# A change to a kernel

A Trainium2 kernel in raw Bass. Each change is traced through the code before it is run; then its result is given, and at the end why.

## The reference

~~~python
import numpy as np
import jax
import jax.numpy as jnp
def _softmax(x, axis=-1):
    return jax.nn.softmax(x, axis=axis)
def _gelu(x):
    return jax.nn.gelu(x, approximate=True)
def _silu(x):
    return jax.nn.silu(x)
def _sigmoid(x):
    return jax.nn.sigmoid(x)
def _layernorm(x, axis=-1, eps=1e-05):
    m = jnp.mean(x, axis=axis, keepdims=True)
    v = jnp.var(x, axis=axis, keepdims=True)
    return (x - m) / jnp.sqrt(v + eps)
def _scatter_add(tgt, idx, src, axis=0):
    return tgt.at[idx].add(src)
def _segment_sum(src, seg, n):
    return jax.ops.segment_sum(src, seg, n)
kernel_name = 'mk_adj_resnorm_d1_adj_r2_bf5a75'
def setup_inputs(seed: int=0):
    np.random.seed(seed)
    _w = jnp.asarray
    def _rec_inputs():
        import jax
        import jax.numpy as jnp
        _gk = jax.random.key(seed)
        x = -0.0002928 + 1 * jax.random.normal(jax.random.fold_in(_gk, 1), (8, 1024, 128), jnp.float32)
        _a = jax.random.bernoulli(jax.random.fold_in(_gk, 2), 0.0078125, (8, 1024, 1024))
        _a = jnp.logical_or(_a, jnp.swapaxes(_a, -1, -2))
        _a = jnp.logical_or(_a, jnp.eye(1024, dtype=bool))
        adj = _a.astype(jnp.int32)
        return (x, adj)
    x, adj = _rec_inputs()
    def _L0_gnn_setup():
        import jax, jax.numpy as jnp
        import numpy as np
        B, N, D_IN, D_OUT, R = (8, 1024, 128, 128, 4)
        key = jax.random.key(seed)
        k1, k2, k3, k4 = jax.random.split(key, 4)
        x = jax.random.normal(k1, (B, N, D_IN), dtype=jnp.float32)
        adj = jnp.zeros((1,), dtype=jnp.float32)
        relation = jax.random.randint(k2, (B, N, N), 0, R + 1, dtype=jnp.int32)
        weight = jax.random.normal(k3, (R, D_IN, D_OUT), dtype=jnp.float32) * 0.05
        bias = jax.random.normal(k4, (D_OUT,), dtype=jnp.float32) * 0.05
        return {'x': x, 'adj': adj, 'relation': relation, 'weight': weight, 'bias': bias}
    _L0_gnn_all = _L0_gnn_setup()
    _L0_gnn_in = {k: v for k, v in _L0_gnn_all.items() if k in ('adj', 'weight', 'bias')}
    del _L0_gnn_all
    return {'x': x, 'adj': adj, 'L0_gnn_adj': _L0_gnn_in['adj'], 'L0_gnn_weight': _L0_gnn_in['weight'], 'L0_gnn_bias': _L0_gnn_in['bias']}
def reference(x, adj, L0_gnn_adj, L0_gnn_weight, L0_gnn_bias):
    import jax
    import jax.numpy as jnp
    def _L0_gnn_ref(x, adj, relation, weight, bias):
        import jax, jax.numpy as jnp
        import numpy as np
        B, N, D_IN, D_OUT, R = (8, 1024, 128, 128, 4)
        rel_ids = jnp.arange(1, weight.shape[0] + 1, dtype=relation.dtype)
        masks = (relation[None] == rel_ids[:, None, None, None]).astype(x.dtype)
        h = jnp.einsum('rbnm,bmd->rbnd', masks, x)
        y = jnp.einsum('rbnd,rdo->bno', h, weight)
        return y + bias
    x = _layernorm(x + _L0_gnn_ref(x, L0_gnn_adj, adj, L0_gnn_weight, L0_gnn_bias), axis=-1)
    return x
_drawn_inputs = setup_inputs
def setup_inputs(seed=0):
    import zlib
    import numpy as np
    out = dict(_drawn_inputs(seed))
    spreads = {}
    factors = {'L0_gnn_bias': 2.706}
    for name, (base, spread) in spreads.items():
        noise = np.random.default_rng([zlib.crc32(name.encode()), seed]).standard_normal(out[name].shape)
        drawn = base * np.exp(spread * noise) if base else spread * noise
        out[name] = jnp.asarray(drawn.astype(out[name].dtype))
    for name, factor in factors.items():
        out[name] = (out[name] * factor).astype(out[name].dtype)
    return out
~~~

## The kernel

This version passes the check below. Parts that the changes do not touch are left out, as marked.

~~~python
from contextlib import ExitStack
import concourse.bass as bass
from concourse import mybir
P = 128
FP32 = mybir.dt.float32
BF16 = mybir.dt.bfloat16
FP16 = mybir.dt.float16
INT32 = mybir.dt.int32
UINT16 = mybir.dt.uint16
FP8 = mybir.dt.float8e4
ALU = mybir.AluOpType
ACT = mybir.ActivationFunctionType
AX = mybir.AxisListType
EPS = 1e-5
LEAST = 2.0 ** -3
MOST = 2.0 ** 15
NEAR = 2.0 ** -12
SLOPE = 4.25 ** 0.5
OFFSET = -SLOPE * (0.5 - NEAR)
MIDDLE = 17.0 / 16.0
class Group:
    def __init__(self, b, first, count, index, place):
        self.b, self.first, self.count, self.index, self.place = b, first, count, index, place
        self.bank = index % 2
        self.units = range(first, first + count)
        self.us = slice(first, first + count)
        self.cols = slice(first * P, (first + count) * P)
class Rows:
    def __init__(self, b, first, count, index):
        self.b, self.first, self.count, self.index = b, first, count, index
        self.units = range(first, first + count)
        self.us = slice(first, first + count)
def adj_resnorm_kernel(nc, x, adj, weight, bias, out):
    B, N, D = x.shape
    R = weight.shape[0]
    J = N // P
    EARLY = 1
    ROOM = 4
    HALF = J // 2
    PAIRS = J // 2
    GU = 4
    FIRST_PACKED = 8
    T_BANKS = 4
    ADJ_SLOTS = 3
    assert J == 8 and R > 1 and B >= 4 and D == P
    def step(b):
        return J
    def rows_of(tensor, b, first, count):
        S = step(b)
        view = tensor[b].rearrange("(k p s) d -> p k s d", p=P, s=S)
        k, s = divmod(first, S)
        if count >= S:
            return view[:, k:k + count // S, :, :]
        return view[:, k, s:s + count, :]
    def units_of(tile, b, first, count):
        part = tile[:, first:first + count, :]
        return part.rearrange("p (k s) d -> p k s d", s=step(b)) if count >= step(b) else part
    def split(b):
        return [(0, 4), (4, 2), (6, 1), (7, 1)] if b == B - 1 else [(0, 4), (4, 4)]
    groups = []
    for b in range(B):
        for place, (first, count) in enumerate(split(b)):
            groups.append(Group(b, first, count, len(groups), place))
    sets = [Rows(b, 0, J, b) for b in range(B - 1)] + [Rows(B - 1, 0, 4, B - 1), Rows(B - 1, 4, 4, B)]
    LAST = len(groups) - 4
    def last_group_of(b):
        return max(g.index for g in groups if g.b == b)
    def group_of(b, u):
        return [g.index for g in groups if g.b == b and u in g.units][0]
    def ends_batch(g):
        return g.index == last_group_of(g.b)
    def unit_no(b, u):
        return J * b + u
    def pair_no(b, k):
        return PAIRS * b + k
    def alone(b, u):
        return b < EARLY
    def packed(b, k):
        return pair_no(b, k) >= FIRST_PACKED
    turns = []
    for b in range(B):
        for u in range(J):
            if packed(b, u // 2) and u % 2 == 0:
                continue
            turns.append(unit_no(b, u))
    def turn_of(b, u):
        return [n for n, v in enumerate(turns) if v >= unit_no(b, u)][0]
    def bank_of(turn):
        return (turn - len(turns)) % T_BANKS
    def loads_of(b, k):
        return 16 * len([c for c in range(b % ADJ_SLOTS, b + 1, ADJ_SLOTS) if not alone(c, 2 * k)])
    def pairs_checked_by(g):
        first = [3, 5, 7, 10]
        if g.index < len(first):
            return first[g.index]
        return min(2 * g.index + 4, PAIRS * B - 2)
    ctx = ExitStack()
    with ctx:
        def sb(name, shape, dt):
            return ctx.enter_context(nc.sbuf_tensor(name, shape, dt))
        def pb(name, shape, dt):
            return ctx.enter_context(nc.psum_tensor(name, shape, dt))
        def sem(name):
            return ctx.enter_context(nc.semaphore(name))
        ident = sb("ident", [P, P], BF16)
        whole_ident = sb("whole_ident", [P, P], FP32)
        ones = sb("ones", [P, 1], FP32)
        row_of_ones = sb("row_of_ones", [1, P], FP32)
        bias_row = sb("bias_row", [1, D], FP32)
        offset = sb("offset", [P, 1], FP32)
        eps = sb("eps", [P, 1], FP32)
        bias_sb = sb("bias_sb", [P, D], FP32)
        w_sb = sb("w_sb", [P, R, D], FP32)
        adj_sb = sb("adj_sb", [P, ADJ_SLOTS, J, N], INT32)
        bytes_of = sb("bytes_of", [P, ROOM, N, 2], FP8)
        mask_t = sb("mask_t", [P, 2, J, N], BF16)
        x_sb = sb("x_sb", [P, B, J, D], FP32)
        x_hi = sb("x_hi", [P, 2, J, D], FP16)
        x_lo = sb("x_lo", [P, 2, J, D], FP16)
        row_max = sb("row_max", [P, B, J], FP32)
        h_all = sb("h_all", [P, R, GU * P], FP32)
        rows = x_sb
        stats = sb("stats", [P, J, 6], FP32)
        moments = sb("moments", [P, B, J, 2], FP32)
        std = sb("std", [P, J], FP32)
        first_guess = sb("first_guess", [P, J], FP32)
        once, twice = (sb(name, [P, J], FP32) for name in ("once", "twice"))
        sixteenth, product, better = (sb(name, [P, J], FP32) for name in ("sixteenth", "product", "better"))
        minus_mean = sb("minus_mean", [P, J], FP32)
        rstd = sb("rstd", [P, B, J], FP32)
# ... lines 131 to 134 left out
        found = sb("found", [P, 1], FP32)
        again = sb("again", [1, 1], INT32)
        ids_t = [pb(f"ids_t{n}", [P, J, P], BF16) for n in range(T_BANKS)]
        h_ps = [pb(f"h_ps{n}", [P, GU * P], FP32) for n in range(2)]
        y_ps = pb("y_ps", [P, GU, D], FP32)
        small = pb("small", [P, 4, J], FP32)
        guess, square, whole, inverse = (small[:, n, :] for n in range(4))
        mean, variance = moments[:, :, :, 0], moments[:, :, :, 1]
        def y_of(g):
            if g.index <= LAST:
                return y_ps
            return ids_t[g.index - LAST][:, :, :].bitcast(FP32).rearrange("p j q -> p (j q)").rearrange("p (n d) -> p n d", d=D)
        s_w = sem("weights_loaded")
        s_bias = sem("bias_loaded")
        s_spread = sem("bias_spread")
        s_biased = sem("bias_ready")
        s_unit = [[sem(f"unit_loaded{b}{u}") if alone(b, u) else None for u in range(J)] for b in range(B)]
        s_x = [sem(f"x_loaded{b}") for b in range(B)]
# ... lines 153 to 157 left out
        s_whole = sem("whole_ident_ready")
        s_const = sem("constants_ready")
        s_still = sem("zeros_ready")
        s_tr = sem("units_transposed")
        s_mask = sem("units_masked")
        s_check = sem("pairs_checked")
        s_hi0, s_lo0 = sem("half_of_first_hi_ready"), sem("half_of_first_lo_ready")
        s_hi = sem("hi_ready")
        s_lo = sem("lo_ready")
        s_rm = sem("row_maxima_ready")
        s_xb = sem("xb_ready")
        s_prod = sem("groups_multiplied")
        s_h = sem("h_copied")
        s_y = sem("groups_projected")
        s_sum = sem("groups_summed")
# ... lines 173 to 177 left out
        s_rstd_last, s_shift_last = sem("last_rstd_ready"), sem("last_shift_ready")
        s_norm = sem("rows_normalised")
        s_aside = sem("last_rows_normalised_by_act")
# ... lines 181 to 183 left out
        s_again = sem("again_ready")
# ... lines 185 to 200 left out
        def second_pass(engine, program):
            engine.wait_ge(s_again, 1)
            with engine.If(engine.value_load(again[0:1, 0:1], min_val=0, max_val=P) > 0):
                engine.drain()
                wait_for_stores(engine)
                engine.sem_inc(s_entered, 1)
                engine.wait_ge(s_entered, 5)
                program(engine)
# ... lines 209 to 282 left out
        def _(sp):
            def load_x(b):
                sp.dma_start(units_of(x_sb[:, b], b, 0, J), rows_of(x, b, 0, J)).then_inc(s_x[b], 16)
            def load_unit(b, u):
                sp.dma_start(adj_sb[:, b, u:u + 1, :], rows_of(adj, b, u, 1)).then_inc(s_unit[b][u], 16)
# ... lines 288 to 291 left out
            def load_adj(b, k):
                slot = b % ADJ_SLOTS
                if b >= ADJ_SLOTS:
                    free(b, k)
                sp.dma_start(units_of(adj_sb[:, slot], b, 2 * k, 2), rows_of(adj, b, 2 * k, 2)).then_inc(s_adj[slot][k], 16)
# ... lines 297 to 300 left out
            for u in range(1, J):
                load_unit(0, u)
                if u == GU:
                    sp.dma_start(w_sb[:, 0, :], weight[0]).then_inc(s_w, 16)
            load_x(1)
            for b in range(EARLY, B):
                for k in range(PAIRS):
                    load_adj(b, k)
                    if k == PAIRS - 1 and b + 1 < B:
                        load_x(b + 1)
            for r in sets:
                sp.wait_ge(s_norm, r.index + 1)
                if r.index >= B - 2:
                    sp.wait_ge(s_aside, r.index - (B - 3))
                if r.index == B:
                    sp.wait_ge(s_done, 1)
# ... lines 317 to 320 left out
        def _(pool):
# ... lines 322 to 327 left out
            def split_hi(b):
                pool.wait_ge(s_x[b], 16)
                pool.wait_ge(s_prod, last_group_of(b - 2) + 1)
                pool.wait_ge(s_rm, b - 1)
                nc.gpsimd.tensor_copy(x_hi[:, b % 2], x_sb[:, b]).then_inc(s_hi, 1)
            def split_lo(b):
                pool.wait_ge(s_hi, b + 1)
                if b >= 2:
                    pool.wait_ge(s_prod, last_group_of(b - 2) + 1)
                nc.gpsimd.tensor_tensor(x_lo[:, b % 2], x_sb[:, b], x_hi[:, b % 2],
                                        ALU.subtract).then_inc(s_lo, 1)
            def add_bias(b):
                pool.wait_ge(s_lo, b + 1)
                nc.gpsimd.tensor_tensor(x_sb[:, b], x_sb[:, b],
                                        bias_sb[:, :].unsqueeze(1).to_broadcast([P, J, D]),
                                        ALU.add).then_inc(s_xb, 1)
            s_six, s_gg, s_vgg, s_better, s_minus = (sem(n) for n in ("sixteenth_ready", "first_product", "second_product",
                                                                      "factor_ready", "minus_mean_ready"))
            def roots(r):
                slot = r.b
                pool.wait_ge(s_var, r.index + 1)
                nc.gpsimd.tensor_scalar(sixteenth[:, r.us], variance[:, slot, r.us], EPS, -1.0 / 16.0,
                                        ALU.add, ALU.mult).then_inc(s_six, 1)
# ... lines 351 to 367 left out
            def normalise(r, units):
                if r.index == B:
                    pool.wait_ge(s_shift_last, 1)
                else:
                    pool.wait_ge(s_shift, r.index + 1)
                slot = r.b
                for u in units:
                    last = nc.gpsimd.tensor_scalar(rows[:, slot, u, :], rows[:, slot, u, :], rstd[:, slot, u:u + 1],
                                                   shift[:, slot, u:u + 1], ALU.mult, ALU.add)
                last.then_inc(s_norm, 1)
            pool.wait_ge(s_biased, 1)
            add_bias(0)
            for b in range(B - 1):
                if b:
                    split_hi(b + 1)
                split_lo(b + 1)
                add_bias(b + 1)
                if b >= 1:
                    roots(sets[b - 1])
# ... lines 387 to 395 left out
        def _(act):
# ... lines 397 to 413 left out
            def split_hi(b, js, loaded, signal):
                act.wait_ge(loaded, 16)
                nc.scalar.activation(x_hi[:, b % 2, js], x_sb[:, b, js], ACT.Copy).then_inc(signal, 1)
            def copy_h(g):
                act.wait_ge(s_prod, g.index + 1)
                nc.scalar.activation(h_all[:, g.bank, 0:g.count * P], h_ps[g.bank][:, 0:g.count * P], ACT.Copy,
                                     scale=0.5).then_inc(s_h, 1)
            def root(r):
                act.wait_ge(s_var, r.index + 1)
                nc.scalar.activation(std[:, r.us], variance[:, r.b, r.us], ACT.Sqrt, scale=0.25,
                                     bias=eps[:, 0:1]).then_inc(s_std, 1)
            def normalise(r, units):
                if r.index == B:
                    act.wait_ge(s_shift_last, 1)
                else:
                    act.wait_ge(s_shift, r.index + 1)
                for u in units:
                    last = nc.scalar.activation(rows[:, r.b, u, :], rows[:, r.b, u, :], ACT.Identity,
                                                bias=shift[:, r.b, u:u + 1], scale=rstd[:, r.b, u:u + 1])
                return last
            act.dma_start(units_of(x_sb[:, 0], 0, 0, J), rows_of(x, 0, 0, J)).then_inc(s_x[0], 16)
            act.dma_start(bias_row[:, :], bias.rearrange("(a d) -> a d", a=1)).then_inc(s_bias, 16)
            act.preload_act_table(ACT.Sqrt)
            split_hi(0, slice(0, HALF), s_x[0], s_hi0)
            split_hi(0, slice(HALF, J), s_x[0], s_hi)
            act.wait_ge(s_const, 1)
            check(0, 0)
            act.wait_ge(s_spread, 1)
            nc.scalar.activation(bias_sb[:, :], y_ps[:, 0, :], ACT.Copy).then_inc(s_biased, 1)
            check(0, 1)
            check(0, 2)
# ... lines 445 to 449 left out
                        root(sets[g.b - 1])
                    if n == 0 and g.index == 1:
                        split_hi(1, slice(0, J), s_x[1], s_hi)
            a, c, e, d = groups[LAST:]
            full, ra, rb = sets[B - 2:]
            copy_h(groups[LAST - 1])
            for k in (c.first // 2, e.first // 2):
                check(a.b, k)
            copy_h(a)
            root(full)
            normalise(full, full.units[4:5])
            copy_h(c)
            normalise(full, full.units[5:6])
            copy_h(e)
            root(ra)
            normalise(full, full.units[6:7])
            copy_h(d)
            normalise(full, full.units[7:]).then_inc(s_aside, 1)
            root(rb)
            normalise(ra, ra.units[2:]).then_inc(s_aside, 1)
            normalise(rb, rb.units[1:2]).then_inc(s_aside, 1)
            second_pass(act, second_act)
        @block.tensor
        def _(pe):
            def next_bank(turn):
                if turn >= T_BANKS:
                    pe.wait_ge(s_mask, turns[turn - T_BANKS] + 1)
                return ids_t[bank_of(turn)]
            def transpose_unit(b, u):
                slot = b % ADJ_SLOTS
                if alone(b, u):
                    pe.wait_ge(s_unit[b][u], 16)
                else:
                    pe.wait_ge(s_adj[slot][u // 2], loads_of(b, u // 2))
                bank = next_bank(turn_of(b, u))
                words = adj_sb[:, slot, u, :].bitcast(BF16).rearrange("p (k q s t) -> p k s t q", q=P, s=step(b), t=2)
                for j in range(J):
                    last = nc.tensor.transpose(bank[:, j, :], words[:, j // step(b), j % step(b), 0, :], ident[:, :])
                last.then_inc(s_tr, 1)
            def transpose_pair(b, k):
                at = pair_no(b, k)
                pe.wait_ge(s_check, at + 1)
                bank = next_bank(turn_of(b, 2 * k))
                words = bytes_of[:, at % ROOM].bitcast(BF16)[:, :, 0].rearrange("p (k q s) -> p k s q", q=P, s=step(b))
                for j in range(J):
                    last = nc.tensor.transpose(bank[:, j, :], words[:, j // step(b), j % step(b), :], ident[:, :])
                last.then_inc(s_tr, 1)
            def products(g, units, part):
                if part is x_hi:
                    pe.wait_ge(s_mask, unit_no(g.b, units[-1]) + 1)
                    if g.index:
                        pe.wait_ge(s_hi, g.b + 1)
                    if g.index >= 2 and units[0] == g.first:
                        pe.wait_ge(s_h, g.index - 1)
                elif g.index:
                    pe.wait_ge(s_lo, g.b + 1)
                to = slice((units[0] - g.first) * P, (units[-1] + 1 - g.first) * P)
                cols = slice(units[0] * P, (units[-1] + 1) * P)
                for j in range(J):
                    if g.index == 0 and units[0] == 0 and j % HALF == 0:
                        pe.wait_ge(((s_hi0, s_hi) if part is x_hi else (s_lo0, s_lo))[j // HALF], 1)
                    last = nc.tensor.matmul(h_ps[g.bank][:, to], part[:, g.b % 2, j, :], mask_t[:, g.b % 2, j, cols],
                                            start=(j == 0 and part is x_hi), stop=(j == J - 1 and part is x_lo))
                if part is x_lo and units[-1] == g.units[-1]:
                    last.then_inc(s_prod, 1)
            def project(g):
                pe.wait_ge(s_h, g.index + 1)
                if g.index == 0:
                    pe.wait_ge(s_w, 16)
                    pe.wait_ge(s_biased, 1)
                elif g.index <= LAST:
                    pe.wait_ge(s_sum, g.index)
                for n in range(g.count):
                    last = nc.tensor.matmul(y_of(g)[:, n, :], h_all[:, g.bank, n * P:(n + 1) * P], w_sb[:, 0, :],
                                            start=g.index < len(groups) - 1, stop=True)
                last.then_inc(s_y, 1)
            def add_x(g):
                pe.wait_ge(s_whole, 1)
                pe.wait_ge(s_xb, g.b + 1)
                nc.tensor.matmul(y_of(g)[:, 0, :], whole_ident[:, :], x_sb[:, g.b, g.first, :], start=True, stop=False)
            def idle_turns(n, count=GU):
                for _ in range(n):
                    nc.tensor.matmul(h_ps[1][:, 0:count * P], mask_t[:, 1, 0, 0:P], mask_t[:, 1, 0, 0:count * P],
                                     start=True, stop=True)
            pe.wait_ge(s_still, 1)
            idle_turns(9)
            pe.wait_ge(s_ident, 1)
# ... lines 537 to 554 left out
            def step_by_two(g, units, b, k):
                if packed(b, k):
                    transpose_pair(b, k)
                    for part in (x_hi, x_lo):
                        products(g, units, part)
                elif (b, k) == (1, 0):
                    products(g, units, x_hi)
                    transpose_unit(b, 2 * k)
                    products(g, units, x_lo)
                    transpose_unit(b, 2 * k + 1)
                else:
                    transpose_unit(b, 2 * k)
                    products(g, units, x_hi)
                    transpose_unit(b, 2 * k + 1)
                    products(g, units, x_lo)
            for g in groups[1:LAST + 1]:
                n = groups[g.index + 1]
                step_by_two(g, g.units[:2], g.b, g.units[2] // 2)
                project(groups[g.index - 1])
                step_by_two(g, g.units[2:], n.b, n.first // 2)
            a, c, e, d = groups[LAST:]
            transpose_pair(e.b, e.first // 2)
            products(c, c.units, x_hi)
            project(a)
            products(c, c.units, x_lo)
            products(e, e.units, x_hi)
            products(e, e.units, x_lo)
            project(c)
            products(d, d.units, x_hi)
            products(d, d.units, x_lo)
            project(e)
            add_x(d)
            project(d)
            pe.wait_ge(s_found, 1)
            nc.tensor.matmul(ids_t[0][0:1, 0, 0:2].bitcast(FP32), found[:, :], ones[:, :],
                             start=True, stop=True).then_inc(s_count, 1)
            second_pass(pe, second_pe)
        @block.vector
        def _(dve):
# ... lines 594 to 596 left out
            def row_maxima(b):
                dve.wait_ge(s_hi, b + 1)
                nc.vector.tensor_reduce(row_max[:, b, :], x_hi[:, b % 2], AX.X, ALU.max,
                                        apply_absolute_value=True).then_inc(s_rm, 1)
            def mask_unit(b, u):
                turn = turn_of(b, u)
                dve.wait_ge(s_tr, turn + 1)
                if b >= 2:
                    dve.wait_ge(s_prod, group_of(b - 2, u) + 1)
                bit = 8 * (u % 2) if packed(b, u // 2) else 0
                nc.vector.tensor_scalar(mask_t[:, b % 2, :, u * P:(u + 1) * P].bitcast(UINT16),
                                        ids_t[bank_of(turn)][:, :, :].bitcast(UINT16), 1 << bit, 14 - bit,
                                        ALU.bitwise_and, ALU.logical_shift_left).then_inc(s_mask, 1)
            def sum_rows(g):
                dve.wait_ge(s_y, g.index + 1)
                dve.wait_ge(s_xb, g.b + 1)
                nc.vector.tensor_tensor(rows[:, g.b, g.us, :], y_of(g)[:, 0:g.count, :],
                                        x_sb[:, g.b, g.us, :], ALU.add).then_inc(s_sum, 1)
            def statistics(g):
                dve.wait_ge(s_sum, g.index + 1)
                for u in g.units:
                    last = nc.vector.bn_stats(stats[:, u, :], rows[:, g.b, u, :])
                last.then_inc(s_st, 1)
            def statistics_of_sum(g):
                dve.wait_ge(s_y, g.index + 1)
                nc.vector.bn_stats(stats[:, g.first, :], y_of(g)[:, 0, :]).then_inc(s_st, 1)
            def combine(r, g, units):
                dve.wait_ge(s_st, g.index + 1)
                for u in units:
                    last = nc.vector.bn_aggr(moments[:, r.b, u, :], stats[:, u, :])
                if units[-1] == r.units[-1]:
                    last.then_inc(s_var, 1)
            def offer_guess(r):
                dve.wait_ge(s_std, r.index + 1)
                if r.index:
                    dve.wait_ge(s_rstd, r.index)
                nc.vector.reciprocal(first_guess[:, r.us], std[:, r.us]).then_inc(s_guess, 1)
            def invert(r):
                dve.wait_ge(s_std, r.index + 1)
                nc.vector.reciprocal(guess[:, r.us], std[:, r.us]).then_inc(s_n[0], 1)
            def times_guess(r):
                dve.wait_ge(s_n[0], 1)
                nc.vector.scalar_tensor_tensor(out=once[:, r.us], in0=variance[:, r.b, r.us], scalar=EPS,
                                               in1=guess[:, r.us], op0=ALU.add, op1=ALU.mult).then_inc(s_n[1], 1)
            def times_guess_again(r):
                dve.wait_ge(s_n[1], 1)
                nc.vector.scalar_tensor_tensor(out=twice[:, r.us], in0=once[:, r.us], scalar=-1.0 / 16.0,
                                               in1=guess[:, r.us], op0=ALU.mult, op1=ALU.mult).then_inc(s_n[2], 1)
            def better_guess(r):
                dve.wait_ge(s_n[2], 1)
                nc.vector.scalar_tensor_tensor(out=rstd[:, r.b, r.us], in0=twice[:, r.us], scalar=0.75,
                                               in1=guess[:, r.us], op0=ALU.add, op1=ALU.mult).then_inc(s_rstd_last, 1)
            def shift_last(r):
                dve.wait_ge(s_rstd_last, 1)
                nc.vector.scalar_tensor_tensor(out=shift[:, r.b, r.us], in0=mean[:, r.b, r.us], scalar=-1.0,
                                               in1=rstd[:, r.b, r.us], op0=ALU.mult, op1=ALU.mult).then_inc(s_shift_last, 1)
            def normalise(r, u, source):
                dve.wait_ge(s_rstd_last, 1)
                return nc.vector.tensor_scalar(rows[:, r.b, u, :], source, mean[:, r.b, u:u + 1], rstd[:, r.b, u:u + 1],
                                               ALU.subtract, ALU.mult)
            def split_lo(b, js, hi, lo):
                dve.wait_ge(hi, 1)
                nc.vector.tensor_tensor(x_lo[:, b % 2, js], x_sb[:, b, js], x_hi[:, b % 2, js],
                                        ALU.subtract).then_inc(lo, 1)
            def find_far():
                dve.wait_ge(s_rm, B)
                nc.vector.tensor_reduce(odd[:, 0:1], row_max[:, :, :], AX.XY, ALU.max).then_inc(s_odd, 1)
                nc.vector.tensor_reduce(odd[:, 1:2], row_max[:, :, :], AX.XY, ALU.min).then_inc(s_odd, 1)
                dve.wait_ge(s_odd, 2)
                nc.vector.tensor_scalar(high[:, :], odd[:, 0:1], MOST, None, ALU.is_ge).then_inc(s_far, 1)
                nc.vector.tensor_scalar(low[:, :], odd[:, 1:2], LEAST, None, ALU.is_lt).then_inc(s_far, 1)
            def find():
                dve.wait_ge(s_check, B * PAIRS)
                nc.vector.tensor_reduce(odd[:, 2:3], squares[:, :], AX.X, ALU.max).then_inc(s_odd, 1)
                dve.wait_ge(s_odd, 3)
                nc.vector.tensor_scalar(wrong[:, :], odd[:, 2:3], 2.0 * N * MIDDLE + 4.0, None, ALU.is_gt).then_inc(s_wrong, 1)
                dve.wait_ge(s_far, 2)
                dve.wait_ge(s_wrong, 1)
                nc.vector.tensor_scalar(found[:, :], wrong[:, :], high[:, 0:1], low[:, 0:1], ALU.max,
                                        ALU.max).then_inc(s_found, 1)
            nc.vector.memset(mask_t[:, 1, 0, 0:GU * P], 0.0).then_inc(s_still, 1)
            nc.vector.memset(eps[:, :], EPS / 4.0)
            nc.vector.memset(ones[:, :], 1.0)
            nc.vector.memset(row_of_ones[:, :], 1.0)
            nc.vector.memset(offset[:, :], OFFSET).then_inc(s_const, 1)
            mask_unit(0, 0)
            split_lo(0, slice(0, HALF), s_hi0, s_lo0)
            split_lo(0, slice(HALF, J), s_hi, s_lo)
            for u in range(1, GU + 2):
                mask_unit(0, u)
            row_maxima(0)
            for g in groups[1:LAST + 1]:
                n = groups[g.index + 1]
                q = groups[g.index - 1]
                mask_unit(g.b, g.units[2])
                mask_unit(g.b, g.units[3])
                if g.place == 0:
                    row_maxima(g.b)
                elif g.b:
                    offer_guess(sets[g.b - 1])
                if g.index == LAST:
                    find_far()
                sum_rows(q)
                mask_unit(n.b, n.units[0])
                mask_unit(n.b, n.units[1])
                statistics(q)
                if ends_batch(q):
                    combine(sets[q.b], q, sets[q.b].units)
            a, c, e, d = groups[LAST:]
            r, ra, rb = sets[B - 2:]
            mask_unit(e.b, e.first)
            mask_unit(d.b, d.first)
            offer_guess(r)
            sum_rows(a)
            statistics(a)
            combine(ra, a, ra.units)
            find()
            sum_rows(c)
            offer_guess(ra)
            statistics(c)
# ... lines 717 to 719 left out
            combine(rb, e, e.units)
            statistics_of_sum(d)
            combine(rb, d, d.units)
            for part in (invert, times_guess, times_guess_again, better_guess, shift_last):
                part(rb)
            normalise(rb, e.first, rows[:, rb.b, e.first, :])
            normalise(rb, d.first, y_of(d)[:, 0, :]).then_inc(s_done, 1)
            dve.wait_ge(s_count, 1)
            nc.vector.tensor_copy(again[:, :], ids_t[0][0:1, 0, 0:2].bitcast(FP32)).then_inc(s_again, 1)
            second_pass(dve, second_dve)
def kernel(x, adj, L0_gnn_adj, L0_gnn_weight, L0_gnn_bias):
    import numpy as np
# ... lines 732 to 736 left out
    args = [nc.dram_tensor(name, a.shape, mybir.dt.from_np(a.dtype), kind="ExternalInput").ap()
            for name, a in arrays.items()]
    out = nc.dram_tensor("out", arrays["x"].shape, FP32, kind="ExternalOutput").ap()
# ... lines 740 to 742 left out
~~~

## The check

Each version is built for the chip and then run in the instruction-level simulator with its race detector on. The run must end, and the outputs must be finite and agree with the reference within bounds. A version can fail by a data race, a semaphore race, a deadlock, NaN or inf, wrong values, a read of memory that it has not written, or a refusal by the build. The simulator fills memory that was never written with NaN and refuses most reads of bytes that still belong to an earlier tile.

## Change 1, to the kernel above

~~~diff
--- before.py
+++ after.py
@@ -18,6 +18,8 @@
 SLOPE = 4.25 ** 0.5
 OFFSET = -SLOPE * (0.5 - NEAR)
 MIDDLE = 17.0 / 16.0
+HIGH_SLOPE = 2.0 / 255.05
+HIGH_OFFSET = -HIGH_SLOPE * (0x3838 + 1.2)
 class Group:
     def __init__(self, b, first, count, index, place):
         self.b, self.first, self.count, self.index, self.place = b, first, count, index, place
@@ -42,7 +44,7 @@
     FIRST_PACKED = 8
     T_BANKS = 4
     ADJ_SLOTS = 3
-    assert J == 8 and R > 1 and B >= 4 and D == P
+    assert J == 8 and 1 < R <= 4 and B >= 4 and D == P
     def step(b):
         return J
     def rows_of(tensor, b, first, count):
@@ -56,13 +58,13 @@
         part = tile[:, first:first + count, :]
         return part.rearrange("p (k s) d -> p k s d", s=step(b)) if count >= step(b) else part
     def split(b):
-        return [(0, 4), (4, 2), (6, 1), (7, 1)] if b == B - 1 else [(0, 4), (4, 4)]
+        return [(0, 2), (2, 2), (4, 2), (6, 1), (7, 1)] if b == B - 1 else [(0, 4), (4, 4)]
     groups = []
     for b in range(B):
         for place, (first, count) in enumerate(split(b)):
             groups.append(Group(b, first, count, len(groups), place))
     sets = [Rows(b, 0, J, b) for b in range(B - 1)] + [Rows(B - 1, 0, 4, B - 1), Rows(B - 1, 4, 4, B)]
-    LAST = len(groups) - 4
+    LAST = len(groups) - 5
     def last_group_of(b):
         return max(g.index for g in groups if g.b == b)
     def group_of(b, u):
@@ -89,8 +91,9 @@
         return (turn - len(turns)) % T_BANKS
     def loads_of(b, k):
         return 16 * len([c for c in range(b % ADJ_SLOTS, b + 1, ADJ_SLOTS) if not alone(c, 2 * k)])
+    Z_TURNS = [5, 7]
     def pairs_checked_by(g):
-        first = [3, 5, 7, 10]
+        first = [3, 5, 8, 10]
         if g.index < len(first):
             return first[g.index]
         return min(2 * g.index + 4, PAIRS * B - 2)
@@ -108,6 +111,7 @@
         row_of_ones = sb("row_of_ones", [1, P], FP32)
         bias_row = sb("bias_row", [1, D], FP32)
         offset = sb("offset", [P, 1], FP32)
+        high_offset = sb("high_offset", [P, 1], FP32)
         eps = sb("eps", [P, 1], FP32)
         bias_sb = sb("bias_sb", [P, D], FP32)
         w_sb = sb("w_sb", [P, R, D], FP32)
@@ -117,13 +121,17 @@
         x_sb = sb("x_sb", [P, B, J, D], FP32)
         x_hi = sb("x_hi", [P, 2, J, D], FP16)
         x_lo = sb("x_lo", [P, 2, J, D], FP16)
+        z_hi = sb("z_hi", [P, J, D], FP16)
+        z_lo = sb("z_lo", [P, J, D], FP16)
         row_max = sb("row_max", [P, B, J], FP32)
-        h_all = sb("h_all", [P, R, GU * P], FP32)
+        h_all = sb("h_all", [P, 4, GU * P], FP32)
+        x_t = h_all[:, 2:4, :]
         rows = x_sb
         stats = sb("stats", [P, J, 6], FP32)
         moments = sb("moments", [P, B, J, 2], FP32)
         std = sb("std", [P, J], FP32)
         first_guess = sb("first_guess", [P, J], FP32)
+        last_guess = sb("last_guess", [P, J], FP32)
         once, twice = (sb(name, [P, J], FP32) for name in ("once", "twice"))
         sixteenth, product, better = (sb(name, [P, J], FP32) for name in ("sixteenth", "product", "better"))
         minus_mean = sb("minus_mean", [P, J], FP32)
@@ -137,13 +145,19 @@
         ids_t = [pb(f"ids_t{n}", [P, J, P], BF16) for n in range(T_BANKS)]
         h_ps = [pb(f"h_ps{n}", [P, GU * P], FP32) for n in range(2)]
         y_ps = pb("y_ps", [P, GU, D], FP32)
-        small = pb("small", [P, 4, J], FP32)
-        guess, square, whole, inverse = (small[:, n, :] for n in range(4))
+        spare = pb("spare", [P, GU, D], FP32)
+        guess, square, whole, inverse = (spare[:, 0, n * J:(n + 1) * J] for n in range(4))
         mean, variance = moments[:, :, :, 0], moments[:, :, :, 1]
         def y_of(g):
-            if g.index <= LAST:
+            if g.index < LAST:
                 return y_ps
-            return ids_t[g.index - LAST][:, :, :].bitcast(FP32).rearrange("p j q -> p (j q)").rearrange("p (n d) -> p n d", d=D)
+            if g.place < 2:
+                return h_ps[g.place][:, :].rearrange("p (n d) -> p n d", d=D)
+            if g.place == 2:
+                return y_ps
+            if g.place == 3:
+                return ids_t[0][:, :, :].bitcast(FP32).rearrange("p j q -> p (j q)").rearrange("p (n d) -> p n d", d=D)
+            return spare
         s_w = sem("weights_loaded")
         s_bias = sem("bias_loaded")
         s_spread = sem("bias_spread")
@@ -165,6 +179,10 @@
         s_hi = sem("hi_ready")
         s_lo = sem("lo_ready")
         s_rm = sem("row_maxima_ready")
+        s_turned, s_kept = sem("halves_of_last_x_transposed"), sem("halves_of_last_x_t_kept")
+        s_z, s_zh, s_zl = sem("halves_of_z_ready"), sem("halves_of_z_hi_ready"), sem("halves_of_z_lo_ready")
+        s_zm = sem("row_maxima_of_z_ready")
+        s_high = sem("second_units_masked_by_act")
         s_xb = sem("xb_ready")
         s_prod = sem("groups_multiplied")
         s_h = sem("h_copied")
@@ -306,8 +324,10 @@
             for b in range(EARLY, B):
                 for k in range(PAIRS):
                     load_adj(b, k)
-                    if k == PAIRS - 1 and b + 1 < B:
+                    if k == PAIRS - 1 and b + 1 < B - 1:
                         load_x(b + 1)
+                    if k == PAIRS - 1 and b == EARLY:
+                        load_x(B - 1)
             for r in sets:
                 sp.wait_ge(s_norm, r.index + 1)
                 if r.index >= B - 2:
@@ -337,7 +357,10 @@
                 nc.gpsimd.tensor_tensor(x_lo[:, b % 2], x_sb[:, b], x_hi[:, b % 2],
                                         ALU.subtract).then_inc(s_lo, 1)
             def add_bias(b):
-                pool.wait_ge(s_lo, b + 1)
+                if b == B - 1:
+                    pool.wait_ge(s_turned, 2)
+                else:
+                    pool.wait_ge(s_lo, b + 1)
                 nc.gpsimd.tensor_tensor(x_sb[:, b], x_sb[:, b],
                                         bias_sb[:, :].unsqueeze(1).to_broadcast([P, J, D]),
                                         ALU.add).then_inc(s_xb, 1)
@@ -378,9 +401,10 @@
             pool.wait_ge(s_biased, 1)
             add_bias(0)
             for b in range(B - 1):
-                if b:
-                    split_hi(b + 1)
-                split_lo(b + 1)
+                if b + 1 < B - 1:
+                    if b:
+                        split_hi(b + 1)
+                    split_lo(b + 1)
                 add_bias(b + 1)
                 if b >= 1:
                     roots(sets[b - 1])
@@ -431,6 +455,16 @@
                     last = nc.scalar.activation(rows[:, r.b, u, :], rows[:, r.b, u, :], ACT.Identity,
                                                 bias=shift[:, r.b, u:u + 1], scale=rstd[:, r.b, u:u + 1])
                 return last
+            def split_z(half):
+                act.wait_ge(s_z, half + 1)
+                nc.scalar.activation(z_hi[:, half * HALF:(half + 1) * HALF], spare[:, :, :], ACT.Copy,
+                                     scale=0.5).then_inc(s_zh, 1)
+            def mask_second(u):
+                act.wait_ge(s_mask, unit_no(B - 1, u) if u < J - 1 else unit_no(B - 1, u) - 1)
+                act.wait_ge(s_prod, group_of(B - 3, u) + 1)
+                nc.scalar.activation(mask_t[:, (B - 1) % 2, :, u * P:(u + 1) * P],
+                                     ids_t[bank_of(turn_of(B - 1, u))][:, :, :].bitcast(UINT16), ACT.Relu,
+                                     scale=HIGH_SLOPE, bias=high_offset[:, 0:1]).then_inc(s_high, 1)
             act.dma_start(units_of(x_sb[:, 0], 0, 0, J), rows_of(x, 0, 0, J)).then_inc(s_x[0], 16)
             act.dma_start(bias_row[:, :], bias.rearrange("(a d) -> a d", a=1)).then_inc(s_bias, 16)
             act.preload_act_table(ACT.Sqrt)
@@ -450,21 +484,19 @@
                         root(sets[g.b - 1])
                     if n == 0 and g.index == 1:
                         split_hi(1, slice(0, J), s_x[1], s_hi)
-            a, c, e, d = groups[LAST:]
+                    if n == 0 and g.index in Z_TURNS:
+                        split_z(Z_TURNS.index(g.index))
+            a, a2, c, e, d = groups[LAST:]
             full, ra, rb = sets[B - 2:]
             copy_h(groups[LAST - 1])
             for k in (c.first // 2, e.first // 2):
                 check(a.b, k)
-            copy_h(a)
+            mask_second(c.units[1])
             root(full)
+            mask_second(d.first)
             normalise(full, full.units[4:5])
-            copy_h(c)
-            normalise(full, full.units[5:6])
-            copy_h(e)
             root(ra)
-            normalise(full, full.units[6:7])
-            copy_h(d)
-            normalise(full, full.units[7:]).then_inc(s_aside, 1)
+            normalise(full, full.units[5:]).then_inc(s_aside, 1)
             root(rb)
             normalise(ra, ra.units[2:]).then_inc(s_aside, 1)
             normalise(rb, rb.units[1:2]).then_inc(s_aside, 1)
@@ -490,6 +522,8 @@
                 at = pair_no(b, k)
                 pe.wait_ge(s_check, at + 1)
                 bank = next_bank(turn_of(b, 2 * k))
+                if at == FIRST_PACKED + 1:
+                    pe.wait_ge(s_kept, 2)
                 words = bytes_of[:, at % ROOM].bitcast(BF16)[:, :, 0].rearrange("p (k q s) -> p k s q", q=P, s=step(b))
                 for j in range(J):
                     last = nc.tensor.transpose(bank[:, j, :], words[:, j // step(b), j % step(b), :], ident[:, :])
@@ -517,14 +551,53 @@
                 if g.index == 0:
                     pe.wait_ge(s_w, 16)
                     pe.wait_ge(s_biased, 1)
-                elif g.index <= LAST:
+                else:
                     pe.wait_ge(s_sum, g.index)
                 for n in range(g.count):
                     last = nc.tensor.matmul(y_of(g)[:, n, :], h_all[:, g.bank, n * P:(n + 1) * P], w_sb[:, 0, :],
-                                            start=g.index < len(groups) - 1, stop=True)
+                                            start=True, stop=True)
                 last.then_inc(s_y, 1)
+            def transpose_last_x(half):
+                if half == 0:
+                    pe.wait_ge(s_whole, 1)
+                    pe.wait_ge(s_x[B - 1], 16)
+                    to = spare
+                else:
+                    to = next_bank(turn_of(FIRST_PACKED // PAIRS, 2))
+                    to = to[:, :, :].bitcast(FP32).rearrange("p j q -> p (j q)").rearrange("p (n d) -> p n d", d=D)
+                for n in range(HALF):
+                    last = nc.tensor.matmul(to[:, n, :], x_sb[:, B - 1, half * HALF + n, :], whole_ident[:, :],
+                                            start=True, stop=True)
+                last.then_inc(s_turned, 1)
+            def weigh_last_x(half):
+                pe.wait_ge(s_kept, half + 1)
+                if half:
+                    pe.wait_ge(s_zl, half)
+                for n in range(HALF):
+                    last = nc.tensor.matmul(spare[:, n, :], x_t[:, half, n * P:(n + 1) * P], w_sb[:, 0, :],
+                                            start=True, stop=True)
+                last.then_inc(s_z, 1)
+            def rows_of_unit(g, u):
+                if u == g.first and g.place < 2:
+                    pe.wait_ge(s_h, LAST - 1 + g.place)
+                if u == g.first and g.place == 2:
+                    pe.wait_ge(s_sum, LAST)
+                pe.wait_ge(s_zl, 2)
+                if g.place < 2 or g.place == 2 and u == g.first:
+                    pe.wait_ge(s_mask, unit_no(g.b, u) + 1)
+                elif g.place == 3:
+                    pe.wait_ge(s_mask, unit_no(g.b, u))
+                else:
+                    pe.wait_ge(s_high, 1 if g.place == 2 else 2)
+                for j in range(J):
+                    for part in (z_hi, z_lo):
+                        last = nc.tensor.matmul(y_of(g)[:, u - g.first, :], mask_t[:, g.b % 2, j, u * P:(u + 1) * P],
+                                                part[:, j, :], start=(j == 0 and part is z_hi and g.place < 4),
+                                                stop=(j == J - 1 and part is z_lo))
+                if u == g.units[-1]:
+                    last.then_inc(s_y, 1)
             def add_x(g):
-                pe.wait_ge(s_whole, 1)
+                pe.wait_ge(s_zl, 2)
                 pe.wait_ge(s_xb, g.b + 1)
                 nc.tensor.matmul(y_of(g)[:, 0, :], whole_ident[:, :], x_sb[:, g.b, g.first, :], start=True, stop=False)
             def idle_turns(n, count=GU):
@@ -567,26 +640,31 @@
                     products(g, units, x_hi)
                     transpose_unit(b, 2 * k + 1)
                     products(g, units, x_lo)
-            for g in groups[1:LAST + 1]:
+            for g in groups[1:LAST]:
                 n = groups[g.index + 1]
                 step_by_two(g, g.units[:2], g.b, g.units[2] // 2)
                 project(groups[g.index - 1])
+                if unit_no(n.b, n.first) == 2 * FIRST_PACKED:
+                    transpose_last_x(0)
+                    transpose_last_x(1)
+                if g.index in Z_TURNS:
+                    weigh_last_x(Z_TURNS.index(g.index))
                 step_by_two(g, g.units[2:], n.b, n.first // 2)
-            a, c, e, d = groups[LAST:]
+            a, a2, c, e, d = groups[LAST:]
+            add_x(d)
+            transpose_pair(a2.b, a2.first // 2)
+            project(groups[LAST - 1])
+            for u in a.units:
+                rows_of_unit(a, u)
+            transpose_pair(c.b, c.first // 2)
+            for u in a2.units:
+                rows_of_unit(a2, u)
             transpose_pair(e.b, e.first // 2)
-            products(c, c.units, x_hi)
-            project(a)
-            products(c, c.units, x_lo)
-            products(e, e.units, x_hi)
-            products(e, e.units, x_lo)
-            project(c)
-            products(d, d.units, x_hi)
-            products(d, d.units, x_lo)
-            project(e)
-            add_x(d)
-            project(d)
+            for g in (c, e, d):
+                for u in g.units:
+                    rows_of_unit(g, u)
             pe.wait_ge(s_found, 1)
-            nc.tensor.matmul(ids_t[0][0:1, 0, 0:2].bitcast(FP32), found[:, :], ones[:, :],
+            nc.tensor.matmul(ids_t[1][0:1, 0, 0:2].bitcast(FP32), found[:, :], ones[:, :],
                              start=True, stop=True).then_inc(s_count, 1)
             second_pass(pe, second_pe)
         @block.vector
@@ -598,6 +676,23 @@
                 dve.wait_ge(s_hi, b + 1)
                 nc.vector.tensor_reduce(row_max[:, b, :], x_hi[:, b % 2], AX.X, ALU.max,
                                         apply_absolute_value=True).then_inc(s_rm, 1)
+            def keep_last_x(half):
+                dve.wait_ge(s_turned, half + 1)
+                if half == 0:
+                    source = spare
+                else:
+                    source = ids_t[bank_of(turn_of(FIRST_PACKED // PAIRS, 2))]
+                    source = source[:, :, :].bitcast(FP32).rearrange("p j q -> p (j q)").rearrange("p (n d) -> p n d", d=D)
+                nc.vector.tensor_copy(x_t[:, half, :].rearrange("p (n d) -> p n d", d=D), source[:, :, :]).then_inc(s_kept, 1)
+            def split_z(half):
+                dve.wait_ge(s_zh, half + 1)
+                js = slice(half * HALF, (half + 1) * HALF)
+                nc.vector.scalar_tensor_tensor(out=z_lo[:, js], in0=spare[:, :, :], scalar=0.5, in1=z_hi[:, js],
+                                               op0=ALU.mult, op1=ALU.subtract).then_inc(s_zl, 1)
+            def row_maxima_of_z():
+                dve.wait_ge(s_zh, 2)
+                nc.vector.tensor_reduce(row_max[:, B - 1, :], z_hi[:, :, :], AX.X, ALU.max,
+                                        apply_absolute_value=True).then_inc(s_zm, 1)
             def mask_unit(b, u):
                 turn = turn_of(b, u)
                 dve.wait_ge(s_tr, turn + 1)
@@ -633,19 +728,19 @@
                 nc.vector.reciprocal(first_guess[:, r.us], std[:, r.us]).then_inc(s_guess, 1)
             def invert(r):
                 dve.wait_ge(s_std, r.index + 1)
-                nc.vector.reciprocal(guess[:, r.us], std[:, r.us]).then_inc(s_n[0], 1)
+                nc.vector.reciprocal(last_guess[:, r.us], std[:, r.us]).then_inc(s_n[0], 1)
             def times_guess(r):
                 dve.wait_ge(s_n[0], 1)
                 nc.vector.scalar_tensor_tensor(out=once[:, r.us], in0=variance[:, r.b, r.us], scalar=EPS,
-                                               in1=guess[:, r.us], op0=ALU.add, op1=ALU.mult).then_inc(s_n[1], 1)
+                                               in1=last_guess[:, r.us], op0=ALU.add, op1=ALU.mult).then_inc(s_n[1], 1)
             def times_guess_again(r):
                 dve.wait_ge(s_n[1], 1)
                 nc.vector.scalar_tensor_tensor(out=twice[:, r.us], in0=once[:, r.us], scalar=-1.0 / 16.0,
-                                               in1=guess[:, r.us], op0=ALU.mult, op1=ALU.mult).then_inc(s_n[2], 1)
+                                               in1=last_guess[:, r.us], op0=ALU.mult, op1=ALU.mult).then_inc(s_n[2], 1)
             def better_guess(r):
                 dve.wait_ge(s_n[2], 1)
                 nc.vector.scalar_tensor_tensor(out=rstd[:, r.b, r.us], in0=twice[:, r.us], scalar=0.75,
-                                               in1=guess[:, r.us], op0=ALU.add, op1=ALU.mult).then_inc(s_rstd_last, 1)
+                                               in1=last_guess[:, r.us], op0=ALU.add, op1=ALU.mult).then_inc(s_rstd_last, 1)
             def shift_last(r):
                 dve.wait_ge(s_rstd_last, 1)
                 nc.vector.scalar_tensor_tensor(out=shift[:, r.b, r.us], in0=mean[:, r.b, r.us], scalar=-1.0,
@@ -659,7 +754,8 @@
                 nc.vector.tensor_tensor(x_lo[:, b % 2, js], x_sb[:, b, js], x_hi[:, b % 2, js],
                                         ALU.subtract).then_inc(lo, 1)
             def find_far():
-                dve.wait_ge(s_rm, B)
+                dve.wait_ge(s_rm, B - 1)
+                dve.wait_ge(s_zm, 1)
                 nc.vector.tensor_reduce(odd[:, 0:1], row_max[:, :, :], AX.XY, ALU.max).then_inc(s_odd, 1)
                 nc.vector.tensor_reduce(odd[:, 1:2], row_max[:, :, :], AX.XY, ALU.min).then_inc(s_odd, 1)
                 dve.wait_ge(s_odd, 2)
@@ -678,6 +774,7 @@
             nc.vector.memset(eps[:, :], EPS / 4.0)
             nc.vector.memset(ones[:, :], 1.0)
             nc.vector.memset(row_of_ones[:, :], 1.0)
+            nc.vector.memset(high_offset[:, :], HIGH_OFFSET)
             nc.vector.memset(offset[:, :], OFFSET).then_inc(s_const, 1)
             mask_unit(0, 0)
             split_lo(0, slice(0, HALF), s_hi0, s_lo0)
@@ -685,7 +782,7 @@
             for u in range(1, GU + 2):
                 mask_unit(0, u)
             row_maxima(0)
-            for g in groups[1:LAST + 1]:
+            for g in groups[1:LAST]:
                 n = groups[g.index + 1]
                 q = groups[g.index - 1]
                 mask_unit(g.b, g.units[2])
@@ -694,23 +791,37 @@
                     row_maxima(g.b)
                 elif g.b:
                     offer_guess(sets[g.b - 1])
-                if g.index == LAST:
+                if g.index == LAST - 1:
                     find_far()
                 sum_rows(q)
+                if unit_no(n.b, n.first) == 2 * FIRST_PACKED:
+                    keep_last_x(0)
+                    keep_last_x(1)
                 mask_unit(n.b, n.units[0])
                 mask_unit(n.b, n.units[1])
                 statistics(q)
                 if ends_batch(q):
                     combine(sets[q.b], q, sets[q.b].units)
-            a, c, e, d = groups[LAST:]
+                if g.index in Z_TURNS:
+                    split_z(Z_TURNS.index(g.index))
+                if g.index == Z_TURNS[-1] + 2:
+                    row_maxima_of_z()
+            a, a2, c, e, d = groups[LAST:]
             r, ra, rb = sets[B - 2:]
-            mask_unit(e.b, e.first)
-            mask_unit(d.b, d.first)
-            offer_guess(r)
+            before = groups[LAST - 1]
+            mask_unit(a2.b, a2.units[0])
+            mask_unit(a2.b, a2.units[1])
+            sum_rows(before)
+            statistics(before)
+            combine(r, before, r.units)
+            mask_unit(c.b, c.units[0])
             sum_rows(a)
             statistics(a)
-            combine(ra, a, ra.units)
-            find()
+            offer_guess(r)
+            mask_unit(e.b, e.first)
+            sum_rows(a2)
+            statistics(a2)
+            combine(ra, a2, ra.units)
             sum_rows(c)
             offer_guess(ra)
             statistics(c)
@@ -720,12 +831,13 @@
             combine(rb, e, e.units)
             statistics_of_sum(d)
             combine(rb, d, d.units)
+            find()
             for part in (invert, times_guess, times_guess_again, better_guess, shift_last):
                 part(rb)
             normalise(rb, e.first, rows[:, rb.b, e.first, :])
             normalise(rb, d.first, y_of(d)[:, 0, :]).then_inc(s_done, 1)
             dve.wait_ge(s_count, 1)
-            nc.vector.tensor_copy(again[:, :], ids_t[0][0:1, 0, 0:2].bitcast(FP32)).then_inc(s_again, 1)
+            nc.vector.tensor_copy(again[:, :], ids_t[1][0:1, 0, 0:2].bitcast(FP32)).then_inc(s_again, 1)
             second_pass(dve, second_dve)
 def kernel(x, adj, L0_gnn_adj, L0_gnn_weight, L0_gnn_bias):
     import numpy as np
~~~

### Trace

1. Diff in order.
 - Constants `HIGH_SLOPE`, `HIGH_OFFSET`; the assert gains `R <= 4`.
 - Last batch split into 2, 2, 2, 1, 1; `LAST = len(groups) - 5`; `Z_TURNS = [5, 7]`; `pairs_checked_by` entry 7 becomes 8.
 - SBUF: `high_offset`, `z_hi`, `z_lo`, `last_guess`; `x_t` aliases `h_all[:, 2:4]`.
 - PSUM: `small` becomes `spare`; `y_of` remapped; seven new semaphores.
 - SP: `load_x(7)` early. Pool: no split of batch 7; `add_bias(7)` waits `s_turned`.
 - ACT: `split_z`, `mask_second`; `copy_h` of the last groups removed.
 - PE: `transpose_last_x`, `weigh_last_x`, `rows_of_unit`, new tail; the count moves to `ids_t[1]`.
 - DVE: `keep_last_x`, `split_z`, `row_maxima_of_z`, new tail, `find` later.

2. Indices. With B=8, groups 0..13 cover batches 0..6 and 14..18 are a, a2, c, e, d. `LAST` = 19-5 = 14, the old value, so the hidden ACT loop bound does not shift. Packed pairs start at (2,0); turns number 16+24 = 40, and batch 7 takes turns 36..39, banks 0..3.

3. Space. `spare` is [128, 4, 128] fp32, 2 KiB, one bank: 4 ids_t + 2 h_ps + y_ps + spare = 8 banks. SBUF grows by 4 KiB for z plus about 36 bytes. Known large tensors (adj 96, mask 32, x 32, bytes 8, halves 8, h_all 8, weights 2 KiB) sum to 186, so the limit near 208 is not close.

4. First transposition. `unit_no(n.b, n.first) == 16` holds at g=3. `load_x(7)` follows `load_x(2)` after batch 1's adjacency, before any `free`, so `s_x[7]` reaches 16. Half 0 goes to `spare`. Half 1 takes `turn_of(2, 2)`: unit 18, first turn value at least 18 is 19, turn 17, bank 1. `next_bank(17)` waits `s_mask` 14, and DVE masked unit 13 at g=2. Could pair 9 overwrite bank 1 early? It has turn 17 and `pe.wait_ge(s_kept, 2)`. DVE reaches `keep_last_x` after `sum_rows(2)`, which needs `project(2)`, issued earlier on PE. Closed.

5. Does `x_t` collide with `copy_h`? `copy_h` writes `h_all[:, g.bank]`, banks 0 and 1 only; `x_t` is 2 and 3. The second pass may use all four, behind `s_entered`; its body is left out.

6. z. `weigh_last_x(0)` at g=5 waits `s_kept` 1, so `spare` was read. ACT reads `spare`, increments `s_zh`; DVE waits `s_zh` before reading it, increments `s_zl`. At g=7 PE waits `s_zl` 1 before overwriting. The two readers never touch the bank together, the collision the Trainium skill's PSUM page describes. `scalar_tensor_tensor` has one PSUM input and one SBUF input, legal. z is half of xW and the mask is 0x4000 = 2.0, so the product is right.

7. Can ACT's `split_z` at g=5 block `project(4)`, which needs `copy_h(4)`? The start of the ACT loop is left out; the printed `n == 0` branches place `split_z` after the root and `split_hi` branches. Iteration 13 must have copied at least group 12 because group 13 is copied after it. Nothing printed puts `copy_h` behind `split_z`. Pair 11, needed by PE before the weighing at g=5, is checked by g=4 (count 12).

8. Counts. `s_hi`: ACT 2, Pool batches 2..6, total 7. `s_lo`: DVE 1 plus Pool 6, total 7. `products` runs to batch 6 and waits at most 7. `row_maxima` runs for 0..6, so `find_far` waits 7 plus `s_zm`, incremented at g=9. `add_bias(7)` waits `s_turned` 2, after PE read raw x. `s_xb` still reaches 8.

9. PE tail. `add_x(d)` waits `s_zl` 2 and `s_xb` 8, so `spare` is free. Pair 29 goes to bank 1; `project(13)` waits `s_h` 14 and `s_sum` 13. Group a writes `h_ps[0]` after `s_h` 13, the copy of group 12; a2 writes `h_ps[1]` after `s_h` 14. c waits `s_sum` 14, so `y_ps` was read. e writes bank 0, whose masks 56 and 57 were waited for. d accumulates onto `add_x` with no start; no other start touches `spare` between. Two units in one bank finish one after the other, so the second start loses no open sum.

10. Mask counts. DVE masks a at the end of the loop: 58; a2: 60; c's first: 61; e: 62. PE waits 57, 58, 59, 60, 61, then 62 for e (`unit_no` without +1 = 62). Units 5 and 7 use `s_high` 1 and 2. ACT waits 61 before reading bank 2 and 62 before bank 3, so DVE has left each bank.

11. Mask arithmetic on ACT. The check's constants give fp8 0x38 for zero and 0x39 for one (1.0 and 1.125). Words: 0x3838 and 0x3839 give negative arguments, Relu 0. 0x3938: 254.8·2/255.05 = 1.998, above the bf16 midpoint 1.9961, so 2.0. 0x3939: 2.0059, below 2.0078, so 2.0. Is a 16-bit PSUM read legal on ScalarE? The Trainium skill's PSUM page permits reads of any dtype; the output is SBUF. `high_offset` is set before the memset carrying `s_const`, for which ACT waits before its first check.

12. Cycle in the tail? ACT: `copy_h(13)`, checks 30 and 31, then `s_mask` 61. DVE reaches 61 via `s_y` 14 and `s_tr` 39, both PE work needing only the foregoing. `root(full)` needs `s_var` 7 from `combine(r, before, ...)`, before mask 61. `s_mask` 62 needs `s_std` 7, `s_rstd` 6, `s_y` 15 and `s_tr` 40; all precede it. c and d then get `s_high`. No loop.

13. Statistics. The removed loop trip for group 14 carried `sum_rows(13)`, its statistics and batch 6's combine; the new tail has each. `s_y` is incremented once per group, to 19. `combine(ra, a2, ra.units)` waits `s_st` 16. `last_guess` is written in `invert` before its three uses.

14. Count. Bank 1's last readers are masks 58 and 59, waited for as `s_mask` 60; e's sum lies in bank 0. `s_aside` still gets three increments, with ACT units 4..7 of the full set covered.

15. Forecast: every printed hazard closes. The riskiest new access is ACT's read of banks 2 and 3 beside DVE, closed by the `s_mask` 61 and 62 waits; the residue is the hidden ACT loop and any hidden wait on removed counts. A pass is expected.

Verdict before the run: it passes the check (chance of passing: 82 in 100).

### Result

The version passed the check.

## Why change 1 passed

A near version failed with a data race:

~~~text
PsumBankConflict: PSUM bank conflict (core 0): DVE READ(ids_t2) and the earlier Activation READ(ids_t2) both use PSUM bank 2, partitions 0-31, and nothing orders them: the earlier instruction is Activation instruction #61 and engine DVE is only synchronized with Activation instructions through #59.
Prior Instruction I-669 : ACT Activation wait:S[groups_multiplied]>=12 out=[dt.bfloat16@mask_t_set+8832:[[16384, 128], [1024, 8], [1, 128]]] in=[dt.uint16@ids_t2_set:[[1024, 128], [1, 1024]], dt.float32@high_offset_set:[[1, 128], [1, 1]], 0.007841599686336012, 0] func=ActivationFunctionType.Relu  update:S[second_units_masked_by_act]++1
[cut]
~~~

From that version to this one:

~~~diff
--- before.py
+++ after.py
@@ -461,5 +461,5 @@
                                      scale=0.5).then_inc(s_zh, 1)
             def mask_second(u):
-                act.wait_ge(s_tr, turn_of(B - 1, u) + 1)
+                act.wait_ge(s_mask, unit_no(B - 1, u) if u < J - 1 else unit_no(B - 1, u) - 1)
                 act.wait_ge(s_prod, group_of(B - 3, u) + 1)
                 nc.scalar.activation(mask_t[:, (B - 1) % 2, :, u * P:(u + 1) * P],
~~~

The riskiest spot is `mask_second`, where ACT reads an `ids_t` bank that DVE's `mask_unit` also reads. Pair 30 (units 60 and 61) has turn 38, bank 2; pair 31 has turn 39, bank 3.

The near version waited `s_tr` for `turn_of(B - 1, u) + 1`, which is 39 for unit 5. DVE's mask of unit 60 waits for the same 39, so one PE increment released both engines and neither waited for the other. The message names an ACT Relu reading `ids_t2` with `groups_multiplied` at least 12, which is `group_of(5, 5) + 1`, and a DVE read of `ids_t2`. The DVE read is likely `mask_unit(c.b, c.units[0])`.

The passing line waits `s_mask` 61 for unit 5. DVE's 61st increment is unit 60's mask, so DVE has finished with bank 2, and no later printed DVE line of the tail reads it. For unit 7 the wait is 62, because unit 61 is masked by ACT and unit 62 is DVE's 62nd mask; that settles bank 3. The message shown does not report a bank 3 conflict in the near version.

The rule comes from the message and from the Trainium skill's PSUM page: two engines may not use one bank and quadrant together, two reads included.

On a chip. No chip run of this version is shown, and a pass in the simulator leaves that open.

The trace in hindsight. The forecast was right. Step 10 decided it: it counted DVE's masks as 58, 60, 61 and 62, and tied ACT's waits of 61 and 62 to DVE having left banks 2 and 3. The near version's message is the failure which that wait prevents.



Step 7 rested on the left-out start of the ACT loop and on how `check` is called there. Step 11 took the two fp8 values from constants while the body of `check` is not printed. Step 5 left the second pass open, as its programs are left out. The pass shows that the loop does not deadlock and that the output is right for this input; whether the second pass ran is not shown, so the mask values are borne out only if it did not.

To carry over. When half of a bank's readers move from DVE to ACT, check that ACT waits for DVE's last read of that bank, or DVE for ACT's, and not only for PE's write, since two reads of one PSUM bank and quadrant also collide. Recount the semaphore for the units that the other engine no longer signals.
